# A change to a kernel

A Trainium2 kernel in raw Bass. Each change is traced through the code before it is run; then its result is given, and at the end why.

## The inputs

From the reference program:

~~~python
kernel_name = 'mk_conv_attn_hybrid_d4_conv_nhwc256_r2_5c16b1'
~~~

The reference program's inputs, by name, type and shape:

~~~text
x: float32 [1, 32, 32, 128]
L0_conv_qkv_w: float32 [384, 128]
L0_conv_qkv_b: float32 [384]
L0_conv_proj_w: float32 [128, 128]
L0_conv_proj_b: float32 [128]
L0_conv_rpb: float32 [8, 13, 13]
L1_conv_wq_proj: float32 [128, 128]
L1_conv_bq_proj: float32 [128]
L1_conv_wk_proj: float32 [128, 128]
L1_conv_bk_proj: float32 [128]
L1_conv_wv_proj: float32 [128, 128]
L1_conv_bv_proj: float32 [128]
L1_conv_wq_a: float32 [128, 128]
L1_conv_bq_a: float32 [128]
L1_conv_wk_a: float32 [128, 128]
L1_conv_bk_a: float32 [128]
L1_conv_wv_a: float32 [128, 128]
L1_conv_bv_a: float32 [128]
L1_conv_wo_a: float32 [128, 128]
L1_conv_bo_a: float32 [128]
L1_conv_conv_w: float32 [5, 5, 128, 128]
L1_conv_conv_b: float32 [128]
L1_conv_ln1_g: float32 [128]
L1_conv_ln1_b: float32 [128]
L1_conv_ln2_g: float32 [128]
L1_conv_ln2_b: float32 [128]
L2_attn_Wqkv: float32 [128, 384]
L2_attn_Wproj: float32 [128, 128]
L2_attn_bproj: float32 [128]
L2_ffn_Wr: float32 [128, 8]
L2_ffn_br: float32 [8]
L2_ffn_ln_g: float32 [8, 128]
L2_ffn_ln_b: float32 [8, 128]
L2_ffn_W1: float32 [8, 128, 512]
L2_ffn_b1: float32 [8, 512]
L2_ffn_W2: float32 [8, 512, 128]
L2_ffn_b2: float32 [8, 128]
L3_attn_W_q: float32 [128, 64]
L3_attn_W_k: float32 [128, 64]
L3_attn_W_v: float32 [128, 64]
L3_attn_W_o: float32 [64, 128]
L3_attn_b_o: float32 [128]
L3_ffn_gate_w: float32 [128, 8]
L3_ffn_gate_b: float32 [8]
L3_ffn_w1: float32 [8, 128, 512]
L3_ffn_b1: float32 [8, 512]
L3_ffn_w2: float32 [8, 512, 128]
L3_ffn_b2: float32 [8, 128]
~~~

## The kernel

This version passes the check below. Parts that the changes do not touch are left out, as marked.

~~~python
from contextlib import ExitStack
import concourse.bass as bass
from concourse import mybir
P = 128
IMG = 32
T = IMG * IMG // P
N = T * P
HALF = 512
F32 = mybir.dt.float32
F32R = mybir.dt.float32r
U32 = mybir.dt.uint32
U8 = mybir.dt.uint8
# ... lines 13 to 35 left out
E = 8
FH = 512
FC = FH // P
# ... lines 39 to 43 left out
COMBINE = [(i, k) for part in range(2) for i in range(2) for k in range(SC // 2 * part, SC // 2 * (part + 1))]
# ... lines 45 to 49 left out
for _name, _cols in (("n0_q_b", 4), ("n0_k_b", 4), ("n1_q_b", 4), ("n1_k_b", 4), ("L0_conv_proj_b", 1),
                     ("L1_conv_bq_proj", 1), ("L1_conv_bk_proj", 1), ("L1_conv_bv_proj", 1),
                     ("L1_conv_conv_b", 1), ("L2_ffn_ln_g", E), ("L2_ffn_ln_b", E), ("L2_ffn_b1", E * FC),
                     ("L3_ffn_b1", E * FC), ("L3_ffn_b2", E)):
    VEC[_name] = (sum(c for _, c in VEC.values()), _cols)
NVEC = sum(c for _, c in VEC.values())
ROWVEC = ["L0_conv_v_b", "L1_conv_bv_a", "L1_conv_bo_a", "L1_conv_ln1_g", "L1_conv_ln1_b", "L1_conv_ln2_g",
          "L1_conv_ln2_b", "L2_attn_bproj", "L3_attn_b_o"]
NROW = len(ROWVEC) * P + 2 * E
# ... lines 59 to 70 stand in the diff
    "pool_made": [("kvpad_zero", 1), ("xb2_ready", 2),
                  ("xb3_ready", 2)],
    "stack_ps": [("n0_st_ps", 16), ("n1_st_ps", 16)],
    "stack_rounded": [("n0_xh", 16), ("n1_xh", 16)],
    "stacked": [("n0_st", 16), ("n1_st", 16)],
# ... lines 76 to 90 left out
    "residual_added": [("n0_add", T), ("n1_add", T), ("n2_add", T), ("n3_add", T)],
# ... lines 92 to 94 left out
for _group in (("ln1", "nb", "nc", "nd"), ("ln2", "nn")):
# ... lines 96 to 109 left out
def build(nc, A, out):
    with ExitStack() as ctx:
# ... lines 112 to 117 left out
        def S(name):
            name = PLACE.get(name, (name, 0))[0]
            if name not in sems:
                sems[name] = ctx.enter_context(nc.semaphore(name))
            return sems[name]
        def at(name, k):
            return S(name), PLACE.get(name, (name, 0))[1] + k
        ps = ctx.enter_context(nc.psum_tensor("ps", [P, 8, HALF], F32))
        ident = sb("ident", [P, P])
# ... lines 127 to 136 left out
        nhalf = sb("nhalf", [P, 8])
# ... lines 138 to 153 left out
        fw2 = sb("fw2", [P, E, FC, P])
        fb2 = sb("fb2", [E, P])
        onesr = sb("onesr", [P, P], F32R)
        rpbT = sb("rpbT", [33, NH8, REL + 2])
        cT = sb("cT", [P, N])
# ... lines 159 to 169 left out
        bK = tabs[:, 2 * N:3 * N].rearrange("p (t c) -> p t c", t=T)
        cK = tabs[:, 3 * N:4 * N].rearrange("p (t c) -> p t c", t=T)
        cwT = tabs[0:E, 4 * N:5 * N]
        kvpad = tabs[:, 5 * N:5 * N + (IMG + 4) ** 2].rearrange("p (r w) -> p r w", r=IMG + 4)
        xT = sb("xT", [P, N])
        nT = sb("nT", [P, N])
# ... lines 176 to 178 left out
        bT = sb("bT", [P, N])
# ... lines 180 to 182 left out
        oT = sb("oT", [P, N])
        aK = sb("aK", [P, T, P])
# ... lines 185 to 201 left out
        b_turned = sb("b_turned", [P, 2, 4])
# ... lines 203 to 211 left out
        st = sb("st", [P, 3, T, 6])
        mv = sb("mv", [P, 3, T, 2])
# ... lines 214 to 217 left out
        ve = sb("ve", [P, 3, T])
        rstd = sb("rstd", [P, 3, T])
# ... lines 220 to 227 left out
        cw = sb("cw", [P, T, E])
# ... lines 229 to 231 left out
        before = sb("before", [P, T, E])
# ... lines 233 to 240 left out
        xpart2 = kr[:, :, :].rearrange("p (b a) n -> p b a n", b=2)
        wpart2 = qr[:, :, :, :].rearrange("p b (a c) n -> p b a (c n)", a=2)
# ... lines 243 to 261 left out
        def hotT(i):
            i %= 6
            return qrf[:, HALF * i:HALF * i + HALF] if i < 4 else krf[:, 2 * SLOTS + HALF * (i - 4):2 * SLOTS + HALF * (i - 3)]
        out_v = out.rearrange("a (t r) w c -> (r w) (a t) c", t=T)
        def row(name):
            k = ROWVEC.index(name) * P
            return rows[:, k:k + P]
        def col(name, i=0):
            k = VEC[name][0] + i
            return vcols[:, k:k + 1]
        def halves(t):
            return t[:, 0:HALF], t[:, HALF:N]
# ... lines 274 to 283 left out
            return [v[0:n] for v, n in zip(vs, n0_counts(t))]
        def n0_counts(t):
            return [min(P, n0_w(t) - P * j) for j in range(len(n0_tiles(t)))]
        def arena_s(t):
            w = NH8 * LR * IMG
# ... lines 289 to 294 stand in the diff
            else:
                eng.wait_ge(*at(f"{name}_ptd", m + 1 - act_copies(m + 1, every)))
        block = ctx.enter_context(nc.Block())
        @block.sync
        def _(sp):
# ... lines 300 to 308 left out
            sp.dma_start(fb2[:, :], A["fb2"]).then_inc(S("fb2_in"), 16)
            sp.wait_ge(*at("conv_ps", 2))
            sp.dma_start(fw2[:, :, :, :], A["m2_w2"]).then_inc(S("fw_in"), 16)
            sp.wait_ge(*at("n1_qm", T))
            sp.dma_start(fw1[:, :, :], A["m2_w1"]).then_inc(S("fw_in"), 16)
            for e in range(E):
                sp.wait_ge(*at("m2_w_high", e + 1))
                sp.wait_ge(*at("m2_w_low", e + 1))
                sp.dma_start(fw1[:, e, :], A["m3_w1"][:, e]).then_inc(S("fv_in"), 16)
                sp.wait_ge(*at("m2_fc2", 2 * (e + 1)))
                sp.dma_start(fw2[:, e, :, :], A["m3_w2"][:, e]).then_inc(S("fv_in"), 16)
            for i in range(2):
                sp.wait_ge(*at(f"y_ready_{i}", 1))
                sp.dma_start(out_v[:, 4 * i:4 * i + 4, :], aK[:, 4 * i:4 * i + 4, :]).then_inc(S("y_out"), 16)
            sp.wait_ge(*at("y_out", 2 * 16))
        @block.gpsimd
        def _(pool):
# ... lines 326 to 342 left out
            link(pool.memset(ident[:, :], 0.0))
            select(ident[:, :], [[-1, P]], 0, 1, ALU.not_equal, 1.0).then_inc(S("ident_ready"), 2)
            pool.wait_ge(*at("ident_ready", 2))
            link(pool.memset(nhalf[:, :], -0.5))
# ... lines 347 to 351 left out
            pool.wait_ge(*at("rmask_ready", 1))
            def root(name, i, src, dst, n):
                pool.wait_ge(*at(f"{name}_var", i + 1))
                pool.tensor_tensor(dst, src, nhalf[:, 0:n], ALU.pow).then_inc(S(f"{name}_root"), 1)
                pool.wait_ge(*at(f"{name}_root", i + 1))
# ... lines 357 to 362 stand in the diff
            link(pool.memset(islow[:, :], 0.0))
            for q in (1, 3):
                link(pool.memset(islow[32 * q:32 * q + 32, 0:1], 1.0))
            link(pool.memset(islow[64:128, 1:2], 1.0))
            link(pool.memset(neglo[:, :], 0.0))
            pool.memset(neglo[64:128, 0:1], -1.0).then_inc(S("islow_ready"), 1)
            pool.wait_ge(*at("islow_ready", 1))
            def copy(dst, src):
                return pool.tensor_scalar(dst, src, 1.0, 0.0, ALU.mult, ALU.add)
            root("g", 0, gv[:, :], grs[:, :], 1)
            pool.wait_ge(*at("first_in", 16))
            for a in range(2):
                pool.tensor_scalar(lowbias[:, 0, a, :], vcols[:, 4 * a:4 * a + 4],
                                   islow[:, a:a + 1], 0.0, ALU.mult, ALU.add).then_inc(S("low_bias"), 1)
# ... lines 377 to 402 left out
            def split_stacks(name):
                for t in range(T):
# ... lines 405 to 410 left out
                    pool.tensor_tensor(qr[:, t % 2, :, :].rearrange("p (g a) n -> p g a n", a=2),
                                       qst[:, :, P * t:P * t + P].unsqueeze(2).broadcast_to([P, 4, 2, P]),
                                       mask2[:, :].unsqueeze(1).unsqueeze(3).broadcast_to([P, 4, 2, P]),
                                       ALU.mult).then_inc(S(f"{name}_qm"), 1)
                    pool.wait_ge(*at(f"{name}_qm", t + 1))
                    if name == "n1":
                        if t == 0:
                            pool.wait_ge(*at("kvpad_ready", 2))
                            pool.tensor_tensor(kv_low, kvpad.rearrange("p r w -> p (r w)"), kv_high[:, :].bitcast(F32),
                                               ALU.subtract).then_inc(S("kv_low"), 1)
# ... lines 421 to 437 left out
            def split_heads(name, src, mask, nh, scores, tiles=T):
                for t in range(tiles):
# ... lines 440 to 445 left out
                    pool.tensor_tensor(qm[:, t % 2, 0:nh, :],
                                       src[:, P * t:P * t + P].unsqueeze(1).broadcast_to([P, nh, P]),
                                       mask[:, :].unsqueeze(2).broadcast_to([P, nh, P]),
                                       ALU.mult).then_inc(S(f"{name}_qm"), 1)
                    pool.wait_ge(*at(f"{name}_qm", t + 1))
            small_consts()
            pool.tensor_scalar(bv_wide, ones[:, :], col("L1_conv_bv_proj"), 0.0, ALU.mult, ALU.add).then_inc(S("bv_wide"), 1)
            pool.wait_ge(*at("bv_wide", 1))
            pool.tensor_tensor(b_kv[:, :], col("L1_conv_bk_proj"), col("L1_conv_bv_proj"), ALU.add).then_inc(S("kv_fold"), 1)
# ... lines 455 to 464 left out
            for a in range(2):
                pool.tensor_scalar(lowbias[:, 1, a, :], b_fold[:, a, :], islow[:, a:a + 1], 0.0,
                                   ALU.mult, ALU.add).then_inc(S("low_bias"), 1)
# ... lines 468 to 473 left out
            pool.tensor_tensor(convw_low[:, :, :], convw[:, :, :], convw_high[:, :, :].bitcast(F32),
                               ALU.subtract).then_inc(S("conv_w_low"), 1)
# ... lines 476 to 485 left out
            copy(ident_r, ident[:, :]).then_inc(S("n2_band"), 1)
# ... lines 487 to 495 left out
            def w_high(e):
                if e == 0:
                    pool.wait_ge(*at("fw_in", 32))
                if e >= 2:
                    pool.wait_ge(*at("m2_fc1", 8 * (e - 1)))
# ... lines 501 to 514 stand in the diff
                    w_high(e + 1)
            def count(dst, pattern, mult):
                return pool.iota(dst, pattern, base=0, channel_multiplier=mult, allow_small_or_imprecise_dtypes=True)
            count(places, [[1, SLOTS]], 0).then_inc(S("places_ready"), 1)
            count(placecol, [[P, SC]], 1).then_inc(S("places_ready"), 1)
# ... lines 520 to 525 left out
            pool.wait_ge(*at("m2_fc1", 8 * E))
            pool.memset(k_high[U:U + 1, :].bitcast(F32), 1.0).then_inc(S("n3_ones"), 1)
            pool.wait_ge(*at("n3_ones", 1))
            token_roots("nc")
            for t in range(0, T, 4):
                v = aK[:, t:t + 4, :]
                pool.wait_ge(*at("nc_norm", t + 4))
                link(pool.tensor_tensor(v, v, row("L3_attn_b_o").unsqueeze(1).broadcast_to([P, 4, P]), ALU.add))
                pool.tensor_tensor(v, v, bK[:, t:t + 4, :], ALU.add).then_inc(S("xb3_ready"), 1)
            for i in range(2):
                pool.wait_ge(*at("n3_k", i + 1))
                copy(halves(k_high)[i][0:U], halves(k_stack)[i][0:U].bitcast(F32)).then_inc(S("n3_k_high"), 1)
                pool.wait_ge(*at("n3_k_high", i + 1))
            token_roots("nd")
            pool.wait_ge(*at("nd_norm", T))
            pool.wait_ge(*at("x_high", 1))
            pool.tensor_tensor(xpart[:, 1, :, :], bK[:, :, :], xpart[:, 0, :, :].bitcast(F32), ALU.subtract).then_inc(S("x_low"), 1)
            pool.wait_ge(*at("m3_slot", 1))
            pool.tensor_tensor(slotd, ident[:, :].unsqueeze(1).broadcast_to([P, T, P]),
                               slot[:, :].unsqueeze(2).broadcast_to([P, T, P]), ALU.mult).then_inc(S("slot_diagonal"), 1)
            pool.wait_ge(*at("y_clean", 1))
            pool.tensor_tensor(aK[:, 0:4, :], aK[:, 0:4, :], cK[:, 0:4, :], ALU.add).then_inc(S("y_ready_0"), 1)
        @block.scalar
        def _(act):
            def evac2(dst, banks, ready, done, bias=None):
                for i in range(2):
                    act.wait_ge(*at(ready, i + 1))
                    if bias is None:
                        ins = act.activation(halves(dst)[i], ps[:, banks[i], :], ACT.Copy)
                    else:
                        ins = act.activation(halves(dst)[i], ps[:, banks[i], :], ACT.Identity, bias=bias)
                    ins.then_inc(S(done), 1)
            def turned_half(dst, bank, ready, done, i, rows=P):
                act.wait_ge(*at(ready, i + 1))
                act.activation(halves(dst)[i][0:rows], ps[0:rows, bank + i, :], ACT.Copy).then_inc(S(done), 1)
            def stack_highs(name, layer):
                for u in range(16):
# ... lines 563 to 566 left out
                    act.activation(pT[:, u % 4, :].bitcast(F32R), ps[:, u % 4, :], ACT.Identity,
                                   bias=lowbias[:, layer, a, k:k + 1], scale=islow[:, a:a + 1]).then_inc(S(f"{name}_xh"), 1)
# ... lines 569 to 590 left out
            act.activation(b_turned[:, :, :], ps[:, 3, 3 * P:3 * P + 8].rearrange("p (a k) -> p a k", a=2),
                           ACT.Copy).then_inc(S("fold_turned"), 1)
            act.wait_ge(*at("fold_ps", 2))
            act.activation(w_fold, ps[:, 3, :].rearrange("p (a c) -> p a c", a=4), ACT.Copy).then_inc(S("fold_made"), 1)
            act.wait_ge(*at("conv_in", 16))
            act.activation(convw_high[:, :, :], convw[:, :, :], ACT.Copy).then_inc(S("conv_w_high"), 1)
            for s in range(HEADS + N0_V + 17):
                n = s - N0_EXP
                if 0 <= n < HEADS:
# ... lines 600 to 602 left out
                    act.activation(v, v, ACT.Exp, bias=nmx[:, t, h:h + 1], scale=-1.0).then_inc(S("n0_p"), 1)
# ... lines 604 to 610 left out
            for dst, done in ((kv_high[:, :].rearrange("p (r w) -> p r w", w=IMG + 4), "kv_high"), (kvpad, "kvpad_ready")):
                for i in range(2):
                    act.wait_ge(*at("kv_ps", i + 1))
                    act.activation(dst[:, 2 + 16 * i:18 + 16 * i, 2:2 + IMG], ps[:, 6 + i, :].rearrange("p (r w) -> p r w", w=IMG),
                                   ACT.Identity, bias=b_kv[:, :]).then_inc(S(done), 1)
            def conv_out(i):
                act.wait_ge(*at("conv_ps", i + 1))
                act.activation(halves(eT)[i], ps[:, 3, :], ACT.Identity, bias=col("L1_conv_conv_b")).then_inc(S("gT_ready"), 1)
            for s in range(HEADS + N1_V + 17):
                n = s - N1_EXP
                if 0 <= n < HEADS:
# ... lines 622 to 624 left out
                    act.activation(pS8[:, n % 8, :], ps[:, n % N1_S, :], ACT.Exp,
                                   bias=nmx[:, n // NH8, n % NH8:n % NH8 + 1]).then_inc(S("n1_p"), 1)
                m = s - N1_T
                if 0 <= m < HEADS and by_act(m, N1_ACT):
                    evac_pT("n1", m, HALF)
                if s in CONV_COPY:
                    conv_out(CONV_COPY.index(s))
                output_steps("n1", s - N1_V)
            for i in range(2):
                turned_half(nT, 0, "na_tps", "na_T", i)
                turned_half(bT, 4, "n2_k_ps", "n2_k", i)
            for s in range(T + 6):
                if s < T:
# ... lines 638 to 640 left out
                    for h in range(NH4):
                        act.activation(pS[:, s % 4, P * h:P * h + P], ps[:, s % 2, P * h:P * h + P], ACT.Exp, bias=nmx[:, s, h:h + 1]).then_inc(S("n2_p"), 1)
# ... lines 643 to 646 left out
                if 0 <= t < T:
                    act.wait_ge(*at("n2_pt", t + 1))
                    if t >= 4:
                        act.wait_ge(*at("n2_pv", t - 3))
                    act.activation(pT[:, t % 4, :], ps[:, 2 + t % 2, :], ACT.Copy).then_inc(S("n2_pta"), 1)
# ... lines 652 to 685 stand in the diff
                act.wait_ge(*at("n3_q_ps", i + 1))
                act.activation(halves(q_high)[i], ps[:, 2 + i, :], ACT.Copy, scale=U ** -0.5).then_inc(S("n3_q_high"), 1)
                act.wait_ge(*at("n3_k_ps", i + 1))
                act.activation(halves(k_masked)[i], ps[:, 4 + i, :], ACT.Copy, scale=neglo[:, 0:1]).then_inc(S("n3_k_masked"), 1)
            def maxima_row(i):
                act.wait_ge(*at("n3_row_ps", i + 1))
                act.activation(halves(q_low)[i][U:U + 1], ps[0:1, 7, :], ACT.Copy).then_inc(S("n3_row"), 1)
            def turned_sums(u):
                act.wait_ge(*at("n3_pv", T * (u // 2 + 1)))
                act.activation(oT[0:U + 1, 2 * P * u:2 * P * u + 2 * P], ps[0:U + 1, 6 + u // 2, 2 * P * (u % 2):2 * P * (u % 2) + 2 * P],
                               ACT.Copy).then_inc(S("n3_oT"), 1)
# ... lines 697 to 709 left out
            evac2(nT, (0, 1), "nd_tps", "nd_T")
            act.activation(xpart[:, 0, :, :], bK[:, :, :], ACT.Copy).then_inc(S("x_high"), 1)
            router_exp("m3")
            act.wait_ge(*at("m3_gathered", T))
            for c in (0, 2):
                w = min(HALF, SLOTS - HALF * c)
                act.activation(xg[:, HALF * c:HALF * c + w], ps[:, c, 0:w], ACT.Copy).then_inc(S("m3_xg_act"), 1)
                if c == 0:
                    act.wait_ge(*at("slotrow_ps", 1))
                    act.activation(slotrow[:, :].rearrange("p (a n) -> p a n", a=2), ps[:, 6:8, :],
                                   ACT.Copy).then_inc(S("slotrow"), 1)
            def turned_high(g):
                act.wait_ge(*at("m3_turned_ps", g + 1))
                k0, k1 = TURNS[g]
                act.activation(ypart[:, 0, k0:k1, :], ps[:, 1 + g % 2, 0:P * (k1 - k0)].rearrange("p (k c) -> p k c", c=P),
                               ACT.Copy).then_inc(S("m3_high"), 1)
            for e in range(E):
                for c in range(FC):
# ... lines 728 to 730 left out
                    act.activation(hid3(e)[:, c, :], ps[:, 3 + 2 * (e % 2) + c // 2, CAP * (c % 2):CAP * (c % 2) + CAP],
                                   ACT.Relu, bias=col("L3_ffn_b1", FC * e + c)).then_inc(S("m3_h"), 1)
# ... lines 733 to 737 left out
            for i in range(2):
                act.wait_ge(*at("m3_combined", 15 + 5 * i))
                act.activation(halves(cT)[i], ps[:, 3 + i, :], ACT.Copy).then_inc(S("m3_outT"), 1)
        @block.tensor
        def _(pe):
            def mm(dst, lhsT, rhs, start=True, stop=True):
                return pe.matmul(dst, lhsT, rhs, start=start, stop=stop, skip_group_check=True)
            def warm(n, bank):
                for _ in range(n):
                    mm(ps[:, bank, 0:2 * P], w0[:, 0, :], first[:, 0:2 * P])
            def turn4(bank, srcs, cols=P, rows=P):
                for j, src in enumerate(srcs):
                    ins = pe.transpose(ps[0:rows, bank, cols * j:cols * j + cols], src, ident[0:cols, 0:cols])
                return ins
# ... lines 752 to 759 left out
            def tokens_to_channels(ready, banks, src, norm):
                for i in range(2):
                    pe.wait_ge(*at(norm, 4 * i + 4))
                    turn4(banks[i], [src[:, 4 * i + j, :] for j in range(4)]).then_inc(S(ready), 1)
# ... lines 764 to 784 left out
            def stack_products(name, k_src, k_w, q_src, q_w):
                for u in range(16):
                    w, src = (q_w, q_src) if u % 2 else (k_w, k_src)
# ... lines 788 to 938 left out
            def channels_half(norm, i):
                pe.wait_ge(*at(f"{norm}_norm", 4 * i + 4))
                turn4(i, [bK[:, 4 * i + j, :] for j in range(4)]).then_inc(S(f"{norm}_tps"), 1)
# ... lines 942 to 949 left out
            for i in range(2):
                channels_half("na", i)
                pe.wait_ge(*at("na_T", i + 1))
                mm(ps[:, 2 + i, :], w2a[:, 0:P], halves(nT)[i]).then_inc(S("n2_q_ps"), 1)
                mm(ps[:, 4 + i, :], w2a[:, P:2 * P], halves(nT)[i]).then_inc(S("n2_k_ps"), 1)
# ... lines 955 to 958 left out
            for s in range(T + 6):
                if s < T:
# ... lines 961 to 966 left out
                    for h in range(NH4):
                        mm(ps[:, s % 2, P * h:P * h + P], qm[:, s % 2, h, :],
                           bT[:, P * s:P * s + P], start=False, stop=h == NH4 - 1).then_inc(S("n2_s"), 1)
                t = s - 4
                if 0 <= t < T:
# ... lines 972 to 974 left out
                    pe.transpose(ps[:, 6, 0:P], oK[:, t % 2, :], ident[:, :]).then_inc(S("n2_ot"), 1)
                t = s - 2
                if 0 <= t < T:
# ... lines 978 to 980 left out
                    turn4(2 + t % 2, [pS[:, t % 4, P * h:P * h + P] for h in range(NH4)]).then_inc(S("n2_pt"), 1)
# ... lines 982 to 990 left out
                if 0 <= t < T:
                    pe.wait_ge(*at("n2_oT", t + 1))
                    if t >= 1:
                        pe.wait_ge(*at("n2_add", t))
                    mm(ps[:, 7, 0:P], oT[:, P * t:P * t + P], w2p[:, :]).then_inc(S("n2_proj"), 1)
            def router(pre, k, bank, src, ready, tiles):
                for t in tiles:
                    if t % 4 == 0:
                        pe.wait_ge(*at(ready, t // 4 + 1))
# ... lines 1000 to 1064 stand in the diff
            channels_half("nc", 0)
            warm(4, 3)
            channels_half("nc", 1)
            pe.wait_ge(*at("w3_twice", 1))
            for i in range(2):
                pe.wait_ge(*at("nc_T", i + 1))
                for a, name in enumerate(("n3_q_ps", "n3_k_ps")):
                    mm(ps[:, 2 + 2 * a + i, :], w3qk[:, a, :, :].rearrange("p r u -> p (r u)"), halves(nT)[i]).then_inc(S(name), 1)
            for i in range(2):
                values_half("n3", i, w3q[:, 2, :], U)
            def n3_scores(t):
                if t >= 2:
                    pe.wait_ge(*at("n3_nmx", t - 1))
                for i in range(2):
                    mm(ps[:, 2 * (t % 2) + i, :], q_high[:, P * t:P * t + P], halves(k_stack)[i], stop=False)
                    ins = mm(ps[:, 2 * (t % 2) + i, :], q_low[0:U, P * t:P * t + P], halves(k_stack)[i][0:U], start=False)
                ins.then_inc(S("n3_s"), 1)
            def n3_maxima_row(i):
# ... lines 1083 to 1085 left out
                for j in range(4):
                    ins = mm(ps[0:1, 7, P * j:P * j + P], nmx[:, 4 * i + j, 0:1], ident[:, :])
# ... lines 1088 to 1101 left out
            def n3_project(t):
# ... lines 1103 to 1107 left out
                mm(ps[:, t % 4, 0:P + 1], oT[0:U + 1, P * t:P * t + P], w3o[:, :]).then_inc(S("n3_proj"), 1)
# ... lines 1109 to 1187 left out
            for e in range(E):
# ... lines 1189 to 1196 left out
                if e >= 2:
                    pe.wait_ge(*at("m3_h", FC * (e - 1)))
# ... lines 1199 to 1215 left out
        def _(dve):
            link = Chain(dve, S("dve_chain"))
            def group_norm(i, bank, norm):
                for k in range(2):
                    ins = dve.bn_stats(st[:, 0, k, :], halves(xT)[k])
                    link(ins)
                link(dve.bn_aggr(mv[:, 0, 0, :], st[:, 0, 0:2, :]))
                link(dve.tensor_copy(ge[:, 0:1], mv[:, 0, 0, 0:1]))
                dve.scalar_tensor_tensor(ge[:, 1:2], mv[:, 0, 0, 0:1], mv[:, 0, 0, 0:1], mv[:, 0, 0, 1:2],
                                         ALU.mult, ALU.add).then_inc(S("gn_stats"), 1)
                dve.wait_ge(*at("gn_avg", i + 1))
                dve.tensor_copy(gm[:, :], ps[:, bank, 0:2]).then_inc(S("gn_read"), 1)
                dve.wait_ge(*at("gn_read", i + 1))
                link(dve.scalar_tensor_tensor(gv[:, :], gm[:, 0:1], gm[:, 0:1], gm[:, 1:2], ALU.mult, ALU.subtract))
                dve.tensor_scalar(gv[:, :], gv[:, :], -1.0, 1e-5, ALU.mult, ALU.add).then_inc(S("g_var"), 1)
                dve.wait_ge(*at("g_root", i + 1))
                for k in range(2):
                    dve.tensor_scalar(halves(nT)[k], halves(xT)[k], gm[:, 0:1], grs[:, :],
                                      ALU.subtract, ALU.mult).then_inc(S(norm), 1)
            def stats_of(name, src, t):
                dve.bn_stats(st[:, NORMS.index(name) % 3, t, :], src[:, t, :]).then_inc(S(f"{name}_norm_st"), 1)
            def mean_of(name, t):
                k = NORMS.index(name) % 3
                dve.wait_ge(*at(f"{name}_norm_st", t + 1))
                dve.bn_aggr(mv[:, k, t, :], st[:, k, t, :]).then_inc(S(f"{name}_norm_mv"), 1)
                if t % 4 == 3:
# ... lines 1242 to 1247 stand in the diff
                dve.tensor_scalar(dst[:, t, :], src[:, t, :], mv[:, k, t, 0:1], rstd[:, k, t:t + 1],
                                  ALU.subtract, ALU.mult).then_inc(S(f"{name}_norm"), 1)
            def half_stats(name, src, i, before):
                dve.wait_ge(*at(f"{before}_norm", 4 * i + 4))
                for t in range(4 * i, 4 * i + 4):
                    stats_of(name, src, t)
                for t in range(4 * i, 4 * i + 4):
                    mean_of(name, t)
            def normalise_half(name, src, dst, i):
                for t in range(4 * i, 4 * i + 4):
                    normalise_tile(name, src, dst, t)
# ... lines 1259 to 1261 left out
            def bias_tables(part):
                dve.wait_ge(*at("bias_ps", part + 1))
                x = ps[:, 4:8, :].rearrange("p b (q c) -> p (b q) c", c=128)[:, :, 0:NH8 * LR]
                x = x.rearrange("p j (h l) -> p h l j", l=LR)
                for k, (tab, l0, l1) in enumerate(((tab_i, 0, LR), (tab_t, LR - KW, LR), (tab_b, 0, KW))):
                    for h in range(0, NH8, 4):
                        ins = dve.tensor_tensor(
                            tab[:, h:h + 4, :, 16 * part:16 * part + 16], x[:, h:h + 4, l0:l1, :],
# ... lines 1270 to 1278 left out
            def stack_lows(name):
                for v in range(16):
                    if name == "n1" and v == 5:
                        dve.wait_ge(*at("loc_ps", 1))
                        for a, bias in enumerate(("L1_conv_bq_proj", "L1_conv_bk_proj")):
                            dve.tensor_scalar(loc[:, a, :], ps[:, 5, T * a:T * a + T], 1.0 / P, col(bias),
                                              ALU.mult, ALU.add).then_inc(S("loc_ready"), 1)
# ... lines 1286 to 1288 left out
                    dst = qst if v % 2 else kr if name == "n0" else kst
                    dve.wait_ge(*at(f"{name}_xh", v + 1))
                    bias = b_fold[:, 1 - v % 2, g:g + 1] if name == "n1" else col("n0_q_b" if v % 2 else "n0_k_b", g)
                    dve.scalar_tensor_tensor(dst[:, g, HALF * i:HALF * i + HALF], ps[:, v % 4, :], bias, pT[:, v % 4, :],
                                             ALU.add, ALU.subtract).then_inc(S(f"{name}_st"), 1)
            dve.wait_ge(*at("first_in", 16))
            stack_lows("n0")
            def evac_values(ready, done, banks, dst, bias=None, halves_of=(0, 1)):
                for i in halves_of:
# ... lines 1298 to 1300 left out
                    src = ps[:, banks[i], 0:w].rearrange("p (t h d) -> p t h d", t=d.shape[1], h=d.shape[2])
# ... lines 1302 to 1440 left out
            def n2_queries(i):
                dve.wait_ge(*at("n2_q_ps", i + 1))
                dve.tensor_scalar(halves(aT)[i], ps[:, 2 + i, :], HD4 ** -0.5, None, ALU.mult).then_inc(S("n2_q"), 1)
# ... lines 1444 to 1451 left out
            for t in range(4, T):
                gain_tile("ln2", cK, "L1_conv_ln2_g", t)
            n2_queries(0)
            for t in range(4, T):
                add_tile("ln2", cK, aK, t)
            half_stats("na", aK, 1, "ln2")
            dve.wait_ge(*at("ones_cols", 3))
            n2_values(0)
            normalise_half("na", aK, bK, 1)
            n2_queries(1)
            n2_values(1)
            for s in range(T + 7):
# ... lines 1464 to 1467 left out
                if 0 <= t < T:
                    dve.wait_ge(*at("n2_add", t + 1))
                    stats_of("nb", aK, t)
# ... lines 1471 to 1473 left out
                    normalise("n2", t, 4 + t % 2, NH4, HD4)
                t = s - 5
                if 0 <= t < T:
                    dve.wait_ge(*at("n2_proj", t + 1))
                    dve.wait_ge(*at("xb2_ready", t // 4 + 1))
# ... lines 1479 to 1491 stand in the diff
                dve.wait_ge(*at(f"{pre}_lg_ps", 2))
                link(dve.tensor_tensor(lg[:, :, :], ps[:, bank, 0:T * E].rearrange("p (t e) -> p t e", e=E),
                                       rrow[:, k, :].unsqueeze(1).broadcast_to([P, T, E]), ALU.add))
                link(dve.tensor_reduce(lm[:, :], lg[:, :, :], AX.X, ALU.max))
                dve.tensor_tensor(lg[:, :, :], lg[:, :, :], over_experts(lm[:, :]), ALU.subtract).then_inc(S(f"{pre}_lg"), 1)
                dve.wait_ge(*at(f"{pre}_lg", 1))
            tril = tril8[:, :, :].unsqueeze(1).broadcast_to([P, T, E, E])
            def rank_experts():
                li = lg[:, :, :].unsqueeze(3).broadcast_to([P, T, E, E])
                lj = lg[:, :, :].unsqueeze(2).broadcast_to([P, T, E, E])
                link(dve.tensor_tensor(cm2, lj, li, ALU.is_equal))
                link(dve.tensor_tensor(cm2, cm2, tril, ALU.mult))
# ... lines 1504 to 1515 stand in the diff
                dve.tensor_tensor(wpart2[:, e % 2, 1, :], fw1[:, e, :], wpart2[:, e % 2, 0, :].bitcast(F32),
                                  ALU.subtract).then_inc(S("m2_w_low"), 1)
            def accumulate(pre, acc):
                for e in range(E):
                    if e + 2 < E:
                        x_low(e + 2)
                        w_low(e + 2)
                    for t in range(T):
                        if t % 4 == 0:
                            dve.wait_ge(*at(f"{pre}_fc2", 2 * e + t // 4 + 1))
                        if e:
                            dve.wait_ge(*at(f"{pre}_acc", T * (e - 1) + t + 1))
                        dve.scalar_tensor_tensor(acc[:, t, :], ps[:, 4 + 2 * (e % 2) + t // 4, P * (t % 4):P * (t % 4) + P],
                                                 cw[:, t, e:e + 1], acc[:, t, :],
                                                 ALU.mult, ALU.add).then_inc(S(f"{pre}_acc"), 1)
                        if e == E - 1 and t % 4 == 3:
                            dve.wait_ge(*at(f"{pre}_acc", T * e + t + 1))
                            for u in range(t - 3, t + 1):
# ... lines 1534 to 1548 stand in the diff
            link(dve.tensor_reduce(sm[:, :], ex[:, :, :], AX.X, ALU.add))
            link(dve.reciprocal(rsm[:, :], sm[:, :]))
            dve.tensor_tensor(cw[:, :, :], ex[:, :, :], over_experts(rsm[:, :]), ALU.mult).then_inc(S("m2_cw"), 1)
            for i in range(2):
                dve.wait_ge(*at("m2_b2_ps", i + 1))
                v = aK[:, 4 * i:4 * i + 4, :]
                dve.tensor_tensor(v, ps[:, 6 + i, :].rearrange("p (t c) -> p t c", t=4), v, ALU.add).then_inc(S("m2_b2"), 1)
            dve.wait_ge(*at("m2_b2", 2))
            accumulate("m2", aK)
            dve.wait_ge(*at("m2_acc", T * E))
            normalise_half("nc", aK, bK, 0)
            normalise_half("nc", aK, bK, 1)
            for i in range(2):
                dve.wait_ge(*at("n3_q_high", i + 1))
                dve.scalar_tensor_tensor(halves(q_low)[i][0:U], ps[0:U, 2 + i, :], U ** -0.5,
                                         halves(q_high)[i][0:U].bitcast(F32), ALU.mult, ALU.subtract).then_inc(S("n3_q"), 1)
                dve.wait_ge(*at("n3_k_masked", i + 1))
                dve.tensor_tensor(halves(k_stack)[i], ps[:, 4 + i, :], halves(k_masked)[i].bitcast(F32),
# ... lines 1567 to 1574 left out
            for t in range(T):
                dve.wait_ge(*at("n3_proj", t + 1))
                link(dve.reciprocal(rs[:, t % 2, 0:1], ps[:, t % 4, P:P + 1]))
                dve.scalar_tensor_tensor(aK[:, t, :], ps[:, t % 4, 0:P], rs[:, t % 2, 0:1], aK[:, t, :],
                                         ALU.mult, ALU.add).then_inc(S("n3_add"), 1)
# ... lines 1580 to 1589 left out
            dve.scalar_tensor_tensor(rank[:, :, :], cw[:, :, :], 1.0, kept[:, :, :], ALU.is_lt, ALU.mult).then_inc(S("m3_hot"), 1)
# ... lines 1591 to 1706 left out
~~~

## The check

Each version is built for the chip and then run in the instruction-level simulator with its race detector on. The run must end, and the outputs must be finite and agree with the reference within bounds. A version can fail by a data race, a semaphore race, a deadlock, NaN or inf, wrong values, a read of memory that it has not written, or a refusal by the build. The simulator fills memory that was never written with NaN and refuses most reads of bytes that still belong to an earlier tile.

## Change 1, to the kernel above

~~~diff
--- before.py
+++ after.py
@@ -59,12 +59,11 @@
 PASSES = ((0, 0), (0, 1), (1, 0))
 NORMS = ["ln1", "ln2", "na", "nb", "nn", "nc", "nd"]
 KINDS = {
-    "turned_ps": [("x1t_ps", 2), ("n1t_ps", 2), ("gt_ps", 2), ("nb_tps", 2),
-                  ("nn_tps", 2), ("nd_tps", 2)],
+    "turned_ps": [("x1t_ps", 2), ("n1t_ps", 2), ("gt_ps", 2), ("nd_tps", 2)],
     "product_ps": [("kv_ps", 2), ("conv_ps", 2)],
     "values_ps": [("n0_v_ps", 3), ("l1_v_ps", 2)],
     "act_copied": [("fold_turned", 2), ("fold_made", 1), ("kv_high", 2), ("kvpad_ready", 2), ("gT_ready", 2),
-                   ("nb_T", 2), ("m2_xT", 2), ("nd_T", 2)],
+                   ("nd_T", 2)],
     "dve_made": [("n0_v", 3), ("loc_sum", 1), ("loc_ready", 2),
                  ("topi_ready", 1), ("l1_v", 2), ("x1_tok", 2), ("n1_tok", 2), ("g_tok", 2)],
     "normalised": [("g0_norm", 2), ("g1_norm", 2)],
@@ -289,6 +288,8 @@
             return arena[:, w * (t % 3):w * (t % 3) + w].rearrange("p (h k) -> p h k", h=NH8)
         def hid(e):
             return arena[:, 4096 * (e % 2):4096 * (e % 2) + 4096].rearrange("p (c n) -> p c n", c=FC)
+        def m2_step(e, n):
+            return (n % FC, n // FC) if e == 0 else (n // 2, n % 2)
         def copied(eng, name, m, every):
             if by_act(m, every):
                 eng.wait_ge(*at(f"{name}_pta", act_copies(m + 1, every)))
@@ -357,6 +358,11 @@
             def token_root(name, i):
                 k = NORMS.index(name) % 3
                 root(name, i, ve[:, k, 4 * i:4 * i + 4], rstd[:, k, 4 * i:4 * i + 4], 4)
+            def router_roots(i):
+                pool.wait_ge(*at("nb_var", i + 1))
+                pool.tensor_tensor(rstd[:, 0:2, 4 * i:4 * i + 4], ve[:, 0:2, 4 * i:4 * i + 4],
+                                   nhalf[:, :].rearrange("p (a t) -> p a t", a=2), ALU.pow).then_inc(S("nb_root"), 1)
+                pool.wait_ge(*at("nb_root", i + 1))
             def token_roots(name):
                 token_root(name, 0)
                 token_root(name, 1)
@@ -501,14 +507,18 @@
                 copy(wpart2[:, e % 2, 0, :], fw1[:, e, :]).then_inc(S("m2_w_high"), 1)
             w_high(0)
             w_high(1)
-            token_roots("nb")
-            token_roots("nn")
+            router_roots(0)
+            router_roots(1)
             for e in range(E):
                 dst = (bT, cT)[e % 2]
                 if e == 0:
-                    pool.wait_ge(*at("m2_xT", 2))
+                    for i in range(2):
+                        pool.wait_ge(*at("m2_xT", i + 1))
+                        pool.tensor_scalar(halves(dst)[i], halves(nT)[i], col("L2_ffn_ln_g", e), col("L2_ffn_ln_b", e),
+                                           ALU.mult, ALU.add).then_inc(S("m2_xe"), 1)
+                    continue
                 if e >= 2:
-                    pool.wait_ge(*at("m2_x_low", e - 1))
+                    pool.wait_ge(*at("m2_x_low", e))
                 pool.tensor_scalar(dst[:, :], nT[:, :], col("L2_ffn_ln_g", e), col("L2_ffn_ln_b", e),
                                    ALU.mult, ALU.add).then_inc(S("m2_xe"), 1)
                 if 1 <= e < E - 1:
@@ -652,34 +662,42 @@
             def router_exp(pre):
                 act.wait_ge(*at(f"{pre}_lg", 1))
                 act.activation(ex[:, :, :], lg[:, :, :], ACT.Exp).then_inc(S(f"{pre}_ex"), 1)
-            def expert_layer(pre, func):
-                def x_high(e):
-                    if e >= 2:
-                        act.wait_ge(*at("m2_fc1", 8 * (e - 1)))
-                    act.activation(xpart2[:, e % 2, 0, :], nT[:, :], ACT.Identity, bias=col("L2_ffn_ln_b", e),
-                                   scale=col("L2_ffn_ln_g", e)).then_inc(S("m2_x_high"), 1)
-                act.wait_ge(*at("m2_xT", 2))
-                x_high(0)
-                x_high(1)
-                router_exp(pre)
-                for e in range(E):
-                    if 1 <= e < E - 1:
-                        x_high(e + 1)
-                    for c in range(2 * FC):
-                        act.wait_ge(*at(f"{pre}_fc1", 2 * FC * e + c + 1))
-                        if e >= 2 and c == 0:
-                            act.wait_ge(*at(f"{pre}_fc2", 2 * (e - 1)))
-                        act.activation(hid(e)[:, c // 2, HALF * (c % 2):HALF * (c % 2) + HALF], ps[:, c % 4, :], func,
-                                       bias=col("L2_ffn_b1", FC * e + c // 2)
-                                       ).then_inc(S(f"{pre}_h"), 1)
-                    if e == 0:
-                        for i in range(2):
-                            act.wait_ge(*at(f"{pre}_cwt_ps", i + 1))
-                            act.activation(cwT[:, HALF * i:HALF * i + HALF], ps[0:E, 4 + i, :],
-                                           ACT.Copy).then_inc(S(f"{pre}_cwT"), 1)
-            evac2(oT, (0, 1), "nb_tps", "nb_T")
-            evac2(nT, (2, 3), "nn_tps", "m2_xT")
-            expert_layer("m2", ACT.Gelu)
+            def x_high(e, part=slice(None)):
+                if e >= 2:
+                    act.wait_ge(*at("m2_fc1", 8 * (e - 1)))
+                act.activation(xpart2[:, e % 2, 0, part], nT[:, part], ACT.Identity, bias=col("L2_ffn_ln_b", e),
+                               scale=col("L2_ffn_ln_g", e)).then_inc(S("m2_x_high"), 1)
+            def first_layer(e, steps):
+                for n in steps:
+                    c, i = m2_step(e, n)
+                    act.wait_ge(*at("m2_fc1", 2 * FC * e + n + 1))
+                    if e >= 2 and n == 0:
+                        act.wait_ge(*at("m2_fc2", 2 * (e - 1)))
+                    act.activation(hid(e)[:, c, HALF * i:HALF * i + HALF], ps[:, n % 4, :], ACT.Gelu,
+                                   bias=col("L2_ffn_b1", FC * e + c)).then_inc(S("m2_h"), 1)
+            for i in range(2):
+                turned_half(nT, 6, "nn_tps", "m2_xT", i)
+                x_high(0, slice(HALF * i, HALF * i + HALF))
+                if i == 0:
+                    act.wait_ge(*at("nb_tps", 1))
+                    act.activation(halves(oT)[0], ps[:, 5, :], ACT.Copy).then_inc(S("nb_T"), 1)
+            first_layer(0, range(0, 4))
+            act.wait_ge(*at("nb_tps", 2))
+            act.activation(halves(oT)[1], ps[:, 4, :], ACT.Copy).then_inc(S("nb_T"), 1)
+            x_high(1)
+            first_layer(0, range(4, 8))
+            first_layer(1, range(0, 3))
+            router_exp("m2")
+            first_layer(1, range(3, 5))
+            x_high(2)
+            first_layer(1, range(5, 8))
+            for i in range(2):
+                act.wait_ge(*at("m2_cwt_ps", i + 1))
+                act.activation(cwT[:, HALF * i:HALF * i + HALF], ps[0:E, 4 + i, :], ACT.Copy).then_inc(S("m2_cwT"), 1)
+            for e in range(2, E):
+                if e < E - 1:
+                    x_high(e + 1)
+                first_layer(e, range(2 * FC))
             for i in range(2):
                 turned_half(nT, 0, "nc_tps", "nc_T", i)
             for i in range(2):
@@ -1000,65 +1018,68 @@
                     ins = mm(ps[:, bank, E * t:E * t + E], src[:, P * t:P * t + P], rout[:, k, :])
                     if t % 4 == 3:
                         ins.then_inc(S(f"{pre}_lg_ps"), 1)
-            def experts(pre, x_ready, w_ready):
-                def fc2(e):
-                    w_ready(e, 1)
-                    for t in range(T):
-                        bank = 4 + 2 * (e % 2) + t // 4
-                        if t % 4 == 0:
-                            if e < 2:
-                                pe.wait_ge(*at(f"{pre}_b2", 2))
-                            else:
-                                pe.wait_ge(*at(f"{pre}_acc", T * (e - 2) + t + 4))
-                            pe.wait_ge(*at(f"{pre}_h", 2 * FC * (e + 1)))
-                        for c in range(FC):
-                            ins = mm(ps[:, bank, P * (t % 4):P * (t % 4) + P], hid(e)[:, c, P * t:P * t + P],
-                                     fw2[:, e, c, :], start=c == 0, stop=c == FC - 1)
-                        if t % 4 == 3:
-                            ins.then_inc(S(f"{pre}_fc2"), 1)
-                def second_biases():
-                    pe.wait_ge(*at("fb2_in", 16))
-                    for i in range(2):
-                        pe.wait_ge(*at(f"{pre}_cwT", i + 1))
-                        for j in range(4):
-                            t = 4 * i + j
-                            ins = mm(ps[:, 6 + i, P * j:P * j + P], cwT[:, P * t:P * t + P], fb2[:, :])
-                        ins.then_inc(S(f"{pre}_b2_ps"), 1)
-                for e in range(E):
-                    x_ready(e)
-                    w_ready(e, 0)
-                    for c in range(2 * FC):
-                        g = 2 * FC * e + c
-                        if g == 2 * FC + 4:
-                            second_biases()
-                        if g >= 4:
-                            pe.wait_ge(*at(f"{pre}_h", g - 3))
-                        for k, (a, b) in enumerate(PASSES):
-                            ins = mm(ps[:, c % 4, :], wpart2[:, e % 2, a, P * (c // 2):P * (c // 2) + P],
-                                     halves(xpart2[:, e % 2, b, :])[c % 2], start=k == 0, stop=k == 2)
-                        ins.then_inc(S(f"{pre}_fc1"), 1)
-                    if e == 0:
-                        pe.wait_ge(*at(f"{pre}_cw", 1))
-                        for i in range(2):
-                            for j in range(4):
-                                ins = pe.transpose(ps[0:E, 4 + i, P * j:P * j + P], cw[:, 4 * i + j, :], ident[:, :])
-                            ins.then_inc(S(f"{pre}_cwt_ps"), 1)
-                    if e:
-                        fc2(e - 1)
-                fc2(E - 1)
-            warm(2, 5)
-            tokens_to_channels("nb_tps", (0, 1), bK, "nb_norm")
-            router("m2", 0, 4, oT, "nb_T", range(0, 4))
-            tokens_to_channels("nn_tps", (2, 3), cK, "nn_norm")
-            router("m2", 0, 4, oT, "nb_T", range(4, T))
-            warm(2, 5)
+            def m2_fc1(e, steps):
+                for n in steps:
+                    c, i = m2_step(e, n)
+                    g = 2 * FC * e + n
+                    if e == 0 and n in (0, FC):
+                        pe.wait_ge(*at("m2_x_low", n // FC + 1))
+                    if e and n == 0:
+                        pe.wait_ge(*at("m2_x_low", e + 2))
+                    if n == 0:
+                        pe.wait_ge(*at("m2_w_low", e + 1))
+                    if g >= 4:
+                        pe.wait_ge(*at("m2_h", g - 3))
+                    for k, (a, b) in enumerate(PASSES):
+                        ins = mm(ps[:, n % 4, :], wpart2[:, e % 2, a, P * c:P * c + P],
+                                 halves(xpart2[:, e % 2, b, :])[i], start=k == 0, stop=k == 2)
+                    ins.then_inc(S("m2_fc1"), 1)
+            def m2_fc2(e):
+                for t in range(T):
+                    bank = 4 + 2 * (e % 2) + t // 4
+                    if t % 4 == 0:
+                        if e == 0:
+                            pe.wait_ge(*at("m2_cwT", 2))
+                        elif e == 1:
+                            pe.wait_ge(*at("m2_b2", 2))
+                        else:
+                            pe.wait_ge(*at("m2_acc", T * (e - 2) + t + 4))
+                        pe.wait_ge(*at("m2_h", 2 * FC * (e + 1)))
+                    for c in range(FC):
+                        ins = mm(ps[:, bank, P * (t % 4):P * (t % 4) + P], hid(e)[:, c, P * t:P * t + P],
+                                 fw2[:, e, c, :], start=c == 0, stop=c == FC - 1)
+                    if t % 4 == 3:
+                        ins.then_inc(S("m2_fc2"), 1)
+            def turned_norm(name, i, bank, src):
+                pe.wait_ge(*at(f"{name}_norm", 4 * i + 4))
+                turn4(bank, [src[:, 4 * i + j, :] for j in range(4)]).then_inc(S(f"{name}_tps"), 1)
+            turned_norm("nn", 0, 6, cK)
+            turned_norm("nb", 0, 5, bK)
+            turned_norm("nn", 1, 7, cK)
+            pe.wait_ge(*at("fw_in", 32))
+            m2_fc1(0, range(0, 4))
+            turned_norm("nb", 1, 4, bK)
+            m2_fc1(0, range(4, 6))
             pe.wait_ge(*at("m2_xT", 2))
-            def m2_w(e, second):
-                pe.wait_ge(*at("fw_in", 32))
-            def m2_parts(e):
-                for name in ("m2_x_high", "m2_x_low", "m2_w_high", "m2_w_low"):
-                    pe.wait_ge(*at(name, e + 1))
-            experts("m2", m2_parts, m2_w)
+            router("m2", 0, 6, oT, "nb_T", range(T))
+            m2_fc1(0, range(6, 8))
+            m2_fc1(1, range(8))
+            pe.wait_ge(*at("m2_cw", 1))
+            for i in range(2):
+                for j in range(4):
+                    ins = pe.transpose(ps[0:E, 4 + i, P * j:P * j + P], cw[:, 4 * i + j, :], ident[:, :])
+                ins.then_inc(S("m2_cwt_ps"), 1)
+            m2_fc2(0)
+            pe.wait_ge(*at("fb2_in", 16))
+            for i in range(2):
+                for j in range(4):
+                    t = 4 * i + j
+                    ins = mm(ps[:, 6 + i, P * j:P * j + P], cwT[:, P * t:P * t + P], fb2[:, :])
+                ins.then_inc(S("m2_b2_ps"), 1)
+            for e in range(2, E):
+                m2_fc1(e, range(8))
+                m2_fc2(e - 1)
+            m2_fc2(E - 1)
             pe.wait_ge(*at("w3_in", 16))
             warm(7, 3)
             pe.wait_ge(*at("m2_acc", T * E))
@@ -1242,6 +1263,18 @@
                     dve.wait_ge(*at(f"{name}_norm_mv", t + 1))
                     dve.tensor_scalar(ve[:, k, t - 3:t + 1], mv[:, k, t - 3:t + 1, 1], 1e-5, None,
                                       ALU.add).then_inc(S(f"{name}_var"), 1)
+            def mean_of_two(t):
+                dve.wait_ge(*at("nb_norm_st", t + 1))
+                dve.bn_aggr(mv[:, 0, t, :], st[:, 0, t, :]).then_inc(S("nb_norm_mv"), 1)
+                if t % 4 == 3:
+                    dve.wait_ge(*at("nb_norm_mv", t + 1))
+                    v = mv[:, 0, t - 3:t + 1, 1]
+                    dve.tensor_scalar(ve[:, 1, t - 3:t + 1], v, 1.0 + 1e-5, 1e-10, ALU.mult, ALU.add)
+                    dve.tensor_scalar(ve[:, 0, t - 3:t + 1], v, 1e-5, None, ALU.add).then_inc(S("nb_var"), 1)
+            def normalise_once_or_twice(name, dst, t):
+                dve.wait_ge(*at("nb_root", t // 4 + 1))
+                dve.tensor_scalar(dst[:, t, :], aK[:, t, :], mv[:, 0, t, 0:1], rstd[:, NORMS.index(name) % 3, t:t + 1],
+                                  ALU.subtract, ALU.mult).then_inc(S(f"{name}_norm"), 1)
             def normalise_tile(name, src, dst, t):
                 k = NORMS.index(name) % 3
                 dve.wait_ge(*at(f"{name}_root", t // 4 + 1))
@@ -1479,13 +1512,13 @@
                     dve.tensor_tensor(aK[:, t, :], ps[:, 7, 0:P], aK[:, t, :], ALU.add).then_inc(S("n2_add"), 1)
                 t = s - 6
                 if 0 <= t < T:
-                    mean_of("nb", t)
-                if s in (T + 4, T + 5):
-                    for t in (2 * (s - T - 4), 2 * (s - T - 4) + 1):
-                        normalise_tile("nb", aK, bK, t)
-                if s == T + 6:
-                    half_stats("nn", bK, 0, "nb")
-            dve.wait_ge(*at("n2_add", T))
+                    mean_of_two(t)
+                if s in (T + 2, T + 3):
+                    for t in (2 * (s - T - 2), 2 * (s - T - 2) + 1):
+                        normalise_once_or_twice("nn", cK, t)
+                if s == T + 4:
+                    for t in (0, 1):
+                        normalise_once_or_twice("nb", bK, t)
             def over_experts(v):
                 return v.unsqueeze(2).broadcast_to([P, T, E])
             def router_logits(pre, k, bank):
@@ -1504,12 +1537,14 @@
                 link(dve.tensor_tensor(cmp_, lj, li, ALU.is_gt))
                 link(dve.tensor_tensor(cmp_, cmp_, cm2, ALU.add))
                 link(dve.tensor_reduce(rank[:, :, :], cmp_, AX.X, ALU.add))
-            def x_low(e):
+            def x_low(e, half=None):
                 if e >= 2:
                     dve.wait_ge(*at("m2_fc1", 8 * (e - 1)))
-                dve.wait_ge(*at("m2_xe", e + 1))
-                dve.wait_ge(*at("m2_x_high", e + 1))
-                dve.tensor_tensor(xpart2[:, e % 2, 1, :], (bT, cT)[e % 2][:, :], xpart2[:, e % 2, 0, :].bitcast(F32),
+                k = half + 1 if e == 0 else e + 2
+                part = slice(None) if half is None else slice(HALF * half, HALF * half + HALF)
+                dve.wait_ge(*at("m2_xe", k))
+                dve.wait_ge(*at("m2_x_high", k))
+                dve.tensor_tensor(xpart2[:, e % 2, 1, part], (bT, cT)[e % 2][:, part], xpart2[:, e % 2, 0, part].bitcast(F32),
                                   ALU.subtract).then_inc(S("m2_x_low"), 1)
             def w_low(e):
                 dve.wait_ge(*at("m2_w_high", e + 1))
@@ -1534,15 +1569,18 @@
                                 stats_of("nc", acc, u)
                             for u in range(t - 3, t + 1):
                                 mean_of("nc", u)
-            normalise_half("nb", aK, bK, 1)
-            half_stats("nn", bK, 1, "nb")
-            for i in range(2):
-                normalise_half("nn", bK, cK, i)
+            for t in (2, 3):
+                normalise_once_or_twice("nb", bK, t)
             w_low(0)
+            for t in range(4, T):
+                normalise_once_or_twice("nn", cK, t)
+            x_low(0, 0)
+            for t in range(4, T):
+                normalise_once_or_twice("nb", bK, t)
+            x_low(0, 1)
             w_low(1)
-            x_low(0)
             x_low(1)
-            router_logits("m2", 0, 4)
+            router_logits("m2", 0, 6)
             rank_experts()
             dve.wait_ge(*at("m2_ex", 1))
             link(dve.scalar_tensor_tensor(ex[:, :, :], rank[:, :, :], 2.0, ex[:, :, :], ALU.is_lt, ALU.mult))
~~~

### Trace

1. Hunks in order.
- KINDS: `nb_tps`, `nn_tps`, `nb_T` and `m2_xT` leave their shared groups; `nd_tps` and `nd_T` shift.
- `m2_step`: step order within an expert.
- Pool: `router_roots` writes `rstd[:, 0:2]`; `m2_xe` for expert 0 comes in two halves; the `m2_x_low` wait changes to `e`.
- ACT: `evac2` and `expert_layer` are replaced by an interleaved sequence over `nT`, `oT`, `xpart2`, `hid`, `cwT` and banks 0-7.
- PE: `experts` is replaced by `m2_fc1`, `m2_fc2`, `turned_norm`; the router moves to bank 6.
- DVE: `mean_of_two`, `normalise_once_or_twice`, halved `x_low`, new order, `router_logits` bank 6, and the `n2_add` T wait removed.

2. KINDS. The four names now fall to `PLACE.get(name, (name, 0))`, so each has its own semaphore with offset 0. `nd_tps` and `nd_T` shift for increment and wait together. This adds four semaphores. The total cannot be formed, since many names are left out.

3. Statistics. Is one normalisation of `aK` equal to two? With variance v, the first output has variance v/(v+e). The product of both roots is 1/sqrt(v + e(v+e)) = 1/sqrt(v(1+e) + e²). The code writes `v, 1.0 + 1e-5, 1e-10`, with e = 1e-5, so the values match. `nn` is index 4, slot 1; `nb` is index 3, slot 0; the slots agree with `ve[:, 1]` and `ve[:, 0]`. `nhalf` has 8 columns, viewed as 2×4, which fits the [P,2,4] operands.

4. Is `ve[:, 1]` published? Only the second `tensor_scalar` increments `nb_var`. It is later on the strict-FIFO Vector queue, so its completion covers the earlier one. Counts: `nb_var` 2 and `nb_root` 2, as before.

5. DVE loop, T = 8. At s=9 `mean_of_two(3)` raises `nb_var` to 1. s=10 and 11 write `cK` tiles 0-3, s=12 writes `bK` tiles 0,1. Pool reaches `router_roots(0)` after `w_high(1)`, whose printed wait is `fw_in` 32, met by the earlier `n1_qm` and `conv_ps`. No cycle. The removed `n2_add` T wait is covered by `dve.wait_ge(*at("n2_add", t + 1))` for t=7 before its stats.

6. PSUM at the new start. Bank 6 is last written by `n2_ot`; PE waited `n2_oT` 8 before its last projection. Bank 7: the write follows `nn_norm` 8, raised after DVE's last `n2_add`. Bank 5: the write follows `nb_norm` 4, which DVE issues after the loop and so after its last `n2` normalisation. ACT reads `bank + i` = 6, 7 for `nn`, and 5 then 4 for `nb`; these match `turned_norm(..., 6/7/5/4)`.

7. ACT's new opening, i=0:
`turned_half(nT, 6, "nn_tps", "m2_xT", i)`
`x_high(0, slice(HALF * i, HALF * i + HALF))`.
The first waits `nn_tps` 1, writes `nT[:, 0:512]` and increments `m2_xT`. The second has `if e >= 2` false, so it waits for nothing, and reads `nT[:, part]`, the same 512 columns. Does anything order write against read? The removed block had `act.wait_ge(*at("m2_xT", 2))` before `x_high(0)`; no ACT wait on `m2_xT` replaces it. The waits that remain on `m2_xT` are on Pool and PE.

8. Does the ACT queue close it? FIFO gives issue order, not visibility. The Trainium skill's Vector engine page says a same-engine read-after-write is unsafe without a semaphore, with a stale read also measured for a ScalarE accumulator output used by the next operation as its scale. The kernel itself waits on its own engine for such pairs: `m2_xT` in the old block and `nb_norm_st` on DVE. Back-to-back ACTIVATEs also overlap by about 93 ns. The pair stays unordered.

9. Trip i=1: `turned_half` waits `nn_tps` 2 and writes `nT[:, 512:1024]`; `x_high` reads it at once, the same gap. The `nb_tps` 1 wait in trip 0 comes after the first pair and concerns `nb_norm`, so it repairs neither.

10. Later `x_high(1)` reads all of `nT`. For half 0, ACT has waited `m2_fc1` 4, which follows `m2_x_low` 1, `m2_xe` 1 and Pool's `m2_xT` 1. For half 1, ACT has only `nb_tps` 2, which rests on `nb_norm` 8, not on `m2_xT` 2. That read also lacks a completion wait.

11. Expert counts. `m2_x_high`, `m2_xe` and `m2_x_low` give 2 for expert 0 and e+2 afterwards. DVE waits `k` = 1, 2, 3, ...; PE waits 1, 2, then e+2. Pool's buffer reuse at e=2 waits `m2_x_low` 2, both halves of expert 0; at e=7 it waits 7, which is x_low(5). All consistent.

12. First expert: n=0..3 gives c=0..3, i=0; n=4..7 gives i=1. ACT uses the same `m2_step`, banks `n % 4`, and PE waits `m2_h` g-3. Expert 1: n=0 gives (0,0), n=7 gives (3,1). All eight hidden pieces are covered.

13. Banks 4-7 later. The router writes bank 6 after `m2_xT` 2. Transposes of `cw` into 4, 5 follow `nb_T` 2 and `m2_cw`. `m2_fc2(0)` waits `m2_cwT` 2; biases into 6, 7 follow the logits read through `m2_cw`; `m2_fc2(1)` waits `m2_b2` 2. These close.

14. Deadlock check: DVE `x_low(1)` needs `m2_x_high` 3, issued by ACT before `router_exp`; `m2_lg` needs router products, issued before `m2_fc1(0, 6..8)`. PE's `m2_cw` wait needs `m2_ex`; ACT reaches it after `m2_fc1` 11, which PE issues before that wait. No cycle appears.

15. Weighing. Arithmetic, banks, counts and progress hold in the printed lines. The one fault is ACT's write of each `nT` half followed by ACT's unwaited reads, in `x_high(0, ...)` and, for the second half, in `x_high(1)` too. It is present on every schedule and is met before any output, so the race detector should report it first. The forecast is a data race on `nT`.

Verdict before the run: it fails with a data race (chance of passing: 7 in 100).

### Result

The version failed with a data race.

~~~text
RaceCondition: Single-core race (core 0)
READ(nT) without proper synchronization with prior op WRITE(nT) which is Activation instruction #319, but this READ is only synchronized with Activation instructions through #318.
Prior Instruction I-1762 : ACT Activation wait:S[nn_tps]>=1 out=[dt.float32@nT_set:[[1024, 128], [1, 512]]] in=[dt.float32@ps_set+3072:[[4096, 128], [1, 512]], 0, 1, 0] func=ActivationFunctionType.Copy  update:S[m2_xT]++1
Current Instruction I-1763 : ACT Activation out=[dt.float32r@kr_set:[[4096, 128], [1, 512]]] in=[dt.float32@nT_set:[[1024, 128], [1, 512]], dt.float32@first_set+541:[[621, 128], [1, 1]], dt.float32@first_set+533:[[621, 128], [1, 1]], 0] func=ActivationFunctionType.Identity  update:S[m2_x_high]++1
~~~

## Trying a fix

Step 7 found it: I-1762 is `turned_half(nT, 6, "nn_tps", "m2_xT", i)` and I-1763 the unwaited `x_high(0, ...)`. A wait by ACT on `m2_xT` at `i + 1` inside the loop mends both trips and, at count 2, step 10's `x_high(1)`.

~~~diff
--- before.py
+++ after.py
@@ -678,4 +678,5 @@
             for i in range(2):
                 turned_half(nT, 6, "nn_tps", "m2_xT", i)
+                act.wait_ge(*at("m2_xT", i + 1))
                 x_high(0, slice(HALF * i, HALF * i + HALF))
                 if i == 0:
~~~

ACT now reads each half of `nT` only after its own write has completed, and `x_high(1)` inherits count 2. The semaphore has offset 0 and exactly two increments, both by ACT copies issued before the waits, so no deadlock is added. The remaining risk is a second fault that the early stop hid, for instance a buffer reuse in left-out lines; the printed handoffs of banks, `xpart2` and `hid` appear closed. Chance of passing: 86 in 100.

The patched version passed the check.

The pass confirms that the wait cures the fault in the simulator (the patched version was not run on a chip). It adds no more order than the reads need. A counted wait inside `x_high` would serve too. No run tested trip 1 or `x_high(1)` alone. The forecast's "issued before the waits" is inexact: the second copy follows trip 0's wait.

## Why change 1 failed

The deciding rule is that queue order alone does not order a write and a later read of the same bytes on one engine; the read must follow an explicit drain or a wait that rests on the write's completion, for example on its own increment or on one that another engine raises after waiting for it, as for half 0 in step 10. The check's message applies it here. Before the change, `act.wait_ge(*at("m2_xT", 2))` stood before `x_high(0)`.

Chip effect: unclear, not run. The Trainium skill's Vector engine page measures stale same-engine reads on VectorE and for a ScalarE accumulator output used as `scale`. Its ScalarE page has back-to-back ACTIVATEs overlapping by about 93 ns. Those pairs differ from this 512-column ScalarE write and read of one half of `nT`, so a stale read here is possible but was not observed.

The trace in hindsight. The forecast before the change was run was right, and steps 7 and 8 decided it by naming the pair.

Step 5 has one false attribution: "after `w_high(1)`, whose printed wait is `fw_in` 32". That wait stands under `if e == 0`, so it belongs to `w_high(0)`; `w_high(1)` takes neither printed wait. The conclusion of no cycle is unaffected.

The failing run confirms step 8 for trip 0. Steps 9 and 10 named further unwaited reads of the second half of `nT`; that run stopped before showing them. In the patched version trip 1 waits for `m2_xT` 2 before both reads. Its pass also supports the counts, banks and progress of steps 3 to 6 and 11 to 14 in the simulator. Step 2 left the semaphore total open because of omitted lines.

To carry over. When an evacuate-then-use block on one engine is split into halves or reordered, list the removed waits and check that each half's read still follows an explicit drain or a wait that rests on its producer's completion, directly or through another engine, even when writer and reader share one engine's queue.
